# A change to a kernel

A Trainium2 kernel in raw Bass. Each change is traced through the code before it is run; then its result is given, and at the end why.

## The inputs

The reference program's inputs, by name, type and shape:

~~~text
x: float32 [4, 2048, 512]
ctx_1024: float32 [4, 154, 512]
g_xattn: float32 [1]
g_ffn: float32 [1]
L0_xattn_Wq: float32 [512, 512]
L0_xattn_Wk: float32 [512, 512]
L0_xattn_Wv: float32 [512, 512]
L0_xattn_Wo: float32 [512, 512]
L0_ffn_W_r: float32 [512, 512]
L0_ffn_W_k: float32 [512, 512]
L0_ffn_W_v: float32 [512, 512]
L0_ffn_mu_r: float32 [512]
L0_ffn_mu_k: float32 [512]
~~~

## The kernel

This version passes the check below. Parts that the changes do not touch are left out, as marked.

~~~python
from contextlib import ExitStack
import concourse.bass as bass
from concourse import mybir
F32 = mybir.dt.float32
F32R = mybir.dt.float32r
F16 = mybir.dt.float16
ALU = mybir.AluOpType
ACT = mybir.ActivationFunctionType
AX = mybir.AxisListType
HI, LO = 0, 1
PRODUCTS = ((HI, HI), (HI, LO), (LO, HI))
def flamingo_block(nc, x, ctx_tokens, g_xattn, g_ffn, Wq, Wk, Wv, Wo, W_r, W_k, W_v, mu_r, mu_k, out):
    B, T, D = x.shape
    S = ctx_tokens.shape[1]
    H = 16
    DH = D // H
    P = 128
    C = D // P
    G = H // 4
    N = 512
    TT = N // P
    BLOCKS = B * T // N
    PER_BATCH = T // N
# ... lines 24 to 27 left out
    assert D == C * P == 512 and DH == 32 and C == G == TT and P < S <= P + TAIL and T % N == 0 and B == 4
# ... lines 29 to 34 left out
    with ExitStack() as ctx:
        def sb(name, shape, dt):
            return ctx.enter_context(nc.sbuf_tensor(name, shape, dt))
        def psum(name):
            return ctx.enter_context(nc.psum_tensor(name, [P, 512], F32))
        def sem(name):
            return ctx.enter_context(nc.semaphore(name))
# ... lines 42 to 48 stand in the diff
        buf4 = sb("buf4", [P, 2, C, N], F32R)
        k_all = sb("k_all", [P, G, S], F32R)
# ... lines 51 to 56 left out
        xa = sb("xa", [P, TT, D], F32)
        x1 = sb("x1", [P, TT, D], F32)
        pq = sb("pq", [P, 5, 2, N], F16)
        place = sb("place", [P, 7, N], F32)
        mm = sb("mm", [P, TT, P], F32)
        mT = sb("mT", [P, N], F32R)
# ... lines 63 to 67 left out
        flag = sb("flag", [P, BLOCKS], F32)
        carry = sb("carry", [P, C], F32)
        mu = sb("mu", [P, 2, C], F32)
# ... lines 71 to 75 left out
        rstd = sb("rstd", [P, 2, TT], F32)
        nm = sb("nm", [P, 2, TT], F32)
# ... lines 78 to 90 stand in the diff
        ident_ready, heads_ready, tails_ready, mask_ready, consts_ready = (
            sem(n) for n in ("ident_ready", "heads_ready", "tails_ready", "mask_ready", "consts_ready"))
# ... lines 93 to 119 left out
        q_done, q_hi, q_copied, q_lo = sem("q_done"), sem("q_hi"), sem("q_copied"), sem("q_lo")
        max_done = sem("max_done")
        reduced = sem("reduced")
        mT_done, mT_ready = sem("mT_done"), sem("mT_ready")
# ... lines 124 to 129 left out
        wo_done, x1_ready = sem("wo_done"), sem("x1_ready")
        x2_done, x2_ready = sem("x2_done"), sem("x2_ready")
        x2_first, carry_ready = sem("x2_first"), sem("carry_ready")
# ... lines 133 to 139 stand in the diff
        score_bank = [s_bank[n % 4] for _ in range(G) for n in range(5)]
        ROUNDS = [[(g, t) for t in range(3)] for g in range(3)] + [[(g, 3) for g in range(3)], [(3, t) for t in range(3)], [(3, 3)]]
        MAX_UNITS = 4 * len(ROUNDS)
# ... lines 143 to 152 stand in the diff
        late = ((Wo, WoT), (W_k, WkT2), (W_r, WrT), (W_v, WvT2))
        weights = early + late
# ... lines 155 to 159 left out
        def w_bank(u):
            return g_bank[u % 2]
        def nat_place(u):
            return u % 8 if u < EARLY_UNITS else u % 4
        def nat(u):
            at = nat_place(u)
            return x1[:, at, :] if at < 4 else pq_nat[:, at - 4, :]
        def nat_loads(u):
            return sum(nat_place(v) == nat_place(u) for v in range(u + 1))
        ctx_nat = place[:, 0:2, :]
        ctx_bank = (o_bank, d_bank)
        TILES, COLUMN = (1, 2, 2), (0, 2 * P, 0)
        FIRST_TILE, FIRST_UNIT = (0, 1, 3), (0, G + 1, 2 * G + 3)
        KV_UNITS = 3 * G + 5
        v_stage = [pq[:, 0, :, :]] + [place[:, n, :].bitcast(F16).rearrange("p (s n) -> p s n", s=2) for n in (4, 5)]
# ... lines 175 to 182 stand in the diff
        @block.sync
        def _(sp):
            def load_weight(u):
                if u >= EARLY_UNITS:
                    sp.wait_ge(w_transposed, u - 3)
                elif u >= 8:
# ... lines 189 to 209 left out
            def load_xa(i, t):
                sp.dma_start(xa[:, t, :], x_tiles[i, t]).then_inc(xa_loaded[t], 16)
            def load_x1(i, t):
                sp.dma_start(x1[:, t, :], x_tiles[i, t]).then_inc(x1_loaded[t], 16)
            def load_keys(i):
                later(sp, scores_done, i * SCORE_UNITS)
                b = i // PER_BATCH
                sp.dma_start(k_all[:, :, 0:P].bitcast(F32), k_scratch[b, :, HI, :, :]).then_inc(k_loaded, 16)
                sp.dma_start(k_all[:, :, P:S].bitcast(F32), kt_scratch[:, HI, :, bass.ds(b * TAIL + OVER, S - P)]).then_inc(k_loaded, 16)
                sp.dma_start(k_low[:, :, :].bitcast(F32), k_scratch[b, :, LO, :, :]).then_inc(k_loaded, 16)
# ... lines 220 to 229 left out
            def store_out(i, t):
                sp.wait_ge(out_ready, i * TT + t + 1)
                sp.dma_start(out_tiles[i, t], x1[:, t, :] if t < TT - 1 else kept).then_inc(out_stored[t], 16)
            def keep_x1(i):
                later(sp, out_stored[TT - 1], 16 * i)
                sp.wait_ge(xn2_ready, (i + 1) * TT)
                sp.dma_start(kept, x1[:, TT - 1, :]).then_inc(x1_kept, 16)
# ... lines 237 to 241 left out
            for n, m in enumerate((mu_r, mu_k)):
                sp.dma_start(mu[:, n, :], m.rearrange("(c p) -> p c", p=P), allow_slow_non_contiguous=True).then_inc(small_loaded, 16)
# ... lines 244 to 257 left out
            load_values(0)
            store_kv(2)
# ... lines 260 to 271 stand in the diff
                    sp.wait_ge(x1_kept, 16 * i)
                    load_x1(i, TT - 1)
# ... lines 274 to 297 left out
            with sp.Fori(1, BLOCKS - 1) as i:
                step(i, True, True)
            step(BLOCKS - 1, True, False)
            for t in range(TT):
                store_out(BLOCKS - 1, t)
            for t in range(TT):
                sp.wait_ge(out_stored[t], 16 * BLOCKS)
        @block.gpsimd
        def _(pool):
# ... lines 307 to 334 left out
            link(nc.gpsimd.memset(flag[:, 0:BLOCKS:PER_BATCH], 0.0))
# ... lines 336 to 339 left out
            def norm(which, i, t):
                n = i * TT + t + 1
                pool.wait_ge(mean_ready[which], 2 * n)
                nc.gpsimd.tensor_tensor(ve[:, which, t:t + 1], mv[:, which, t, 1:2], eps[:, :], ALU.add).then_inc(var_eps_ready[which], 1)
                pool.wait_ge(var_eps_ready[which], n)
                nc.gpsimd.tensor_tensor(rstd[:, which, t:t + 1], ve[:, which, t:t + 1], minus_half[:, :], ALU.pow).then_inc(rstd_ready[which], 1)
                pool.wait_ge(rstd_ready[which], n)
                nc.gpsimd.tensor_tensor(nb[:, which, t:t + 1], nm[:, which, t:t + 1], rstd[:, which, t:t + 1], ALU.mult).then_inc(norm_ready[which], 1)
            def first_column(i):
                later(pool, r_done, i * TT)
                later(pool, carry_ready, i)
                nc.gpsimd.tensor_tensor(x2[:, :, 0], carry[:, :], flag[:, bass.ds(i, 1)].to_broadcast([P, C]), ALU.mult).then_inc(x2_first, 1)
            def difference(i, c):
                if c == 0:
                    pool.wait_ge(x2_ready, i * TT + TT)
                    pool.wait_ge(x2_first, i + 1)
# ... lines 356 to 367 stand in the diff
            def k2_square(i, c):
                pool.wait_ge(relu_ready, i * C + c + 1)
                nc.gpsimd.tensor_tensor(k2[c % 2], k2[c % 2], k2[c % 2], ALU.mult).then_inc(k2_ready, 1)
            def k2_low(i, c):
                pool.wait_ge(k2_hi, i * C + c + 1)
                nc.gpsimd.tensor_tensor(buf1[:, LO, c, :], k2[c % 2], buf1[:, HI, c, :].bitcast(F32), ALU.subtract).then_inc(k2_lo, 1)
            def attn_low(i, g):
                pool.wait_ge(attn_hi, i * G + g + 1)
                nc.gpsimd.tensor_tensor(buf3[:, LO, g, :], attn32, buf3[:, HI, g, :].bitcast(F32), ALU.subtract).then_inc(attn_lo, 1)
            def output(i, t):
                if t == TT - 1:
                    pool.wait_ge(x1_kept, 16 * (i + 1))
# ... lines 380 to 396 stand in the diff
                q_low(0, g)
# ... lines 398 to 424 stand in the diff
                    output(i - 1, TT - 1)
            step(0, False, True)
# ... lines 427 to 433 stand in the diff
        def _(act):
            def high(dst, src, done):
                nc.scalar.activation(dst, src, ACT.Copy).then_inc(done, 1)
            def weight_high(u):
                act.wait_ge(w_transposed, u + 1)
                dst = weights[u // C][1][:, HI, :, P * (u % C):P * (u % C) + P]
                src = w_bank(u)[:, :].rearrange("p (c n) -> p c n", c=C)
                if u // C in gate_of:
                    act.wait_ge(dve_small, 3)
                    nc.scalar.activation(dst, src, ACT.Copy, scale=gate_of[u // C]).then_inc(w_hi, 1)
                else:
                    high(dst, src, w_hi)
            def ctx_high(item):
                for m in range(TILES[item]):
# ... lines 448 to 451 left out
                    high(buf3[:, HI, :, col:col + P], ctx_bank[m][:, :].rearrange("p (c n) -> p c n", c=C), ctx_hi)
            def keys_high(item):
                width = P * TILES[item]
                for g in range(G):
# ... lines 456 to 459 left out
                    high(buf4[:, HI, g, COLUMN[item]:COLUMN[item] + width], s_bank[u % 3][:, 0:width], kv_hi)
            def values_high(item):
                for m in range(TILES[item]):
                    u = FIRST_UNIT[item] + G + m
                    act.wait_ge(kv_done, u + 1)
                    if item == 0:
                        act.wait_ge(mask_ready, 1)
                        nc.scalar.activation(v_place(0, 0)[:, HI, :], s_bank[u % 3][:, :], ACT.Copy, scale=mask[:, :]).then_inc(kv_hi, 1)
# ... lines 468 to 479 left out
            def norm1(i, t):
                act.wait_ge(norm_ready[0], i * TT + t + 1)
                nc.scalar.activation(xa[:, t, :], xa[:, t, :], ACT.Identity, bias=nb[:, 0, t:t + 1],
                                     scale=rstd[:, 0, t:t + 1]).then_inc(xn1_ready, 1)
# ... lines 484 to 489 left out
            for t in range(TT):
                norm1(0, t)
            values_high(2)
            def norm2(i, t, pre):
                if t >= 2:
                    act.wait_ge(x2_done, i * TT + t - 1)
                elif pre:
                    act.wait_ge(xT_done, (i + 1) * TT + t + 1)
                act.wait_ge(norm_ready[1], i * TT + t + 1)
                nc.scalar.activation(xn2[t % 2], x1[:, t, :], ACT.Identity, bias=nb[:, 1, t:t + 1],
                                     scale=rstd[:, 1, t:t + 1]).then_inc(xn2_ready, 1)
            def xT_high(i, t):
# ... lines 502 to 517 stand in the diff
            def exps(i, g, n):
                m = 5 * g + n
                bank = score_bank[m]
                act.wait_ge(scores_done, i * SCORE_UNITS + m + 1)
                later(act, av_done, i * G + g)
                nc.scalar.activation(pq[:, n, HI, :], bank[:, :], ACT.Exp, scale=SCALE).then_inc(p_hi, 1)
                nc.scalar.activation(bank[:, :], bank[:, :], ACT.Exp, scale=SCALE).then_inc(p_full, 1)
            def tanh_r(i, t):
                act.wait_ge(r_done, i * TT + t + 1)
                if t >= 2:
# ... lines 528 to 534 stand in the diff
                high(buf3[:, HI, g, :], attn32, attn_hi)
            def x2_copy(i, t):
                act.wait_ge(x2_done, i * TT + t + 1)
                later(act, r_done, i * TT)
                nc.scalar.activation(x2[:, :, 1 + P * t:1 + P * t + P],
# ... lines 540 to 550 stand in the diff
            act.wait_ge(kv_done, KV_UNITS)
# ... lines 552 to 555 left out
            for g in range(G):
                q_split(0, g, False)
            def step(i, ffn, pre):
# ... lines 559 to 575 stand in the diff
                if ffn:
                    k2_high(i - 1, 2)
                    tanh_r(i - 1, 0)
                    k2_high(i - 1, 3)
# ... lines 580 to 582 left out
                for g in range(1, G):
                    exps(i, g, 0)
# ... lines 585 to 591 stand in the diff
                    exps(i, g, 4)
                    if ffn:
                        tanh_r(i - 1, g)
                    else:
# ... lines 596 to 602 stand in the diff
                        xT_high(i + 1, t)
                if not ffn:
                    for u in late_units(1 + G):
# ... lines 606 to 637 stand in the diff
        @block.vector
        def _(dve):
            def low(dst, src, hi, done):
                nc.vector.tensor_tensor(dst, src, hi.bitcast(F32), ALU.subtract).then_inc(done, 1)
            dve.wait_ge(heads_ready, 1)
            nc.vector.tensor_copy(negsel[:, :, :].rearrange("p g n -> p (g n)"), place[:, 6, :]).then_inc(dve_small, 1)
            def weight_low(units):
                for u in units:
                    dve.wait_ge(w_hi, u + 1)
                    wT, cols = weights[u // C][1], slice(P * (u % C), P * (u % C) + P)
                    src = w_bank(u)[:, :].rearrange("p (c n) -> p c n", c=C)
                    if u // C in gate_of:
                        nc.vector.scalar_tensor_tensor(wT[:, LO, :, cols], src, gate_of[u // C], wT[:, HI, :, cols].bitcast(F32),
                                                       ALU.mult, ALU.subtract).then_inc(w_lo, 1)
                    else:
                        low(wT[:, LO, :, cols], src, wT[:, HI, :, cols], w_lo)
            def ctx_low(item):
                for m in range(TILES[item]):
                    cols = slice(COLUMN[item] + P * m, COLUMN[item] + P * m + P)
                    dve.wait_ge(ctx_hi, FIRST_TILE[item] + m + 1)
                    low(buf3[:, LO, :, cols], ctx_bank[m][:, :].rearrange("p (c n) -> p c n", c=C), buf3[:, HI, :, cols], ctx_lo)
            def keys_low(item):
                cols = slice(COLUMN[item], COLUMN[item] + P * TILES[item])
                for g in range(G):
                    u = FIRST_UNIT[item] + g
                    dve.wait_ge(kv_hi, u + 1)
                    low(buf4[:, LO, g, cols], s_bank[u % 3][:, 0:P * TILES[item]], buf4[:, HI, g, cols], kv_lo)
            def values_low(item):
                for m in range(TILES[item]):
                    u, v = FIRST_UNIT[item] + G + m, v_place(item, m)
                    dve.wait_ge(kv_hi, u + 1)
                    if item == 0:
                        nc.vector.scalar_tensor_tensor(v[:, LO, :], s_bank[u % 3][:, :], mask[:, :], v[:, HI, :],
                                                       ALU.mult, ALU.subtract).then_inc(kv_lo, 1)
                    else:
                        nc.vector.tensor_tensor(v[:, LO, :], s_bank[u % 3][:, :], v[:, HI, :], ALU.subtract).then_inc(kv_lo, 1)
            def moments(which, i, t, src):
                nc.vector.bn_stats(stats[:, which, t, :], src).then_inc(bn_ready[which], 1)
                dve.wait_ge(bn_ready[which], i * TT + t + 1)
                nc.vector.tensor_scalar(nm[:, which, t:t + 1], stats[:, which, t, 1:2], stats[:, which, t, 4:5], -0.5,
                                        ALU.add, ALU.mult).then_inc(mean_ready[which], 1)
                nc.vector.bn_aggr(mv[:, which, t, :], stats[:, which, t, :]).then_inc(mean_ready[which], 1)
            def moments1(i, t):
                dve.wait_ge(xa_loaded[t], 16 * (i + 1))
                moments(0, i, t, xa[:, t, :])
# ... lines 683 to 686 left out
            nc.vector.reduce_max(mask[:, :], tail_rows[:, :], AX.X).then_inc(mask_ready, 1)
# ... lines 688 to 696 left out
            for t in range(2, TT):
                moments1(0, t)
            values_low(2)
            dve.wait_ge(gates_ready, 1)
            nc.vector.tensor_scalar(gate[:, 2:3], gate_tanh[:, 0:1], 1.0, None, ALU.mult).then_inc(dve_small, 1)
            nc.vector.tensor_scalar(gate[:, 3:4], gate_tanh[:, 1:2], 0.5, None, ALU.mult).then_inc(dve_small, 1)
# ... lines 703 to 705 left out
            def xT_low(i, t):
                dve.wait_ge(xT_hi, i * TT + t + 1)
                cols = slice(P * t, P * t + P)
                src = xT_bank[t][:, :].rearrange("p (c n) -> p c n", c=C)
                nc.vector.tensor_tensor(xnT[:, LO, :, cols], src, xnT[:, HI, :, cols].bitcast(F32), ALU.subtract).then_inc(xT_lo, 1)
            def reduce_max(i, r, heads=range(4)):
                (g, t), pairs = ROUNDS[r][0], len(ROUNDS[r])
                for j in heads:
                    if r == j == 0:
                        later(dve, mT_done, i)
                    dve.wait_ge(max_done, i * MAX_UNITS + 4 * r + j + 1)
                    scores = s_bank[j][:, 0:S * pairs].rearrange("p (n s) -> p n s", n=pairs)
                    column = TAIL * j + g
                    maxima = mm[:, t:t + pairs, column] if ROUNDS[r][-1][1] > t else mm[:, t, column:column + pairs]
                    nc.vector.reduce_max(maxima, scores, AX.X).then_inc(reduced, 1)
            def p_low(i, g, n):
                dve.wait_ge(p_full, i * SCORE_UNITS + 5 * g + n + 1)
                nc.vector.tensor_tensor(pq[:, n, LO, :], score_bank[5 * g + n][:, :], pq[:, n, HI, :], ALU.subtract).then_inc(p_lo, 1)
            def attend(i, g):
                n = i * G + g + 1
                dve.wait_ge(av_done, n)
# ... lines 727 to 733 stand in the diff
                dve.wait_ge(recip_ready, n)
                nc.vector.transpose(attn32, recip[:, :, None].to_broadcast([P, N // 32, 32])).then_inc(recip_spread, 1)
                dve.wait_ge(recip_spread, n)
                nc.vector.tensor_tensor(attn32, o_bank[:, :], attn32, ALU.mult).then_inc(attn32_ready, 1)
            def k_relu(i, c):
                dve.wait_ge(k_done, i * C + c + 1)
# ... lines 740 to 746 stand in the diff
                dve.wait_ge(v_done, i * TT + t + 1)
                nc.vector.scalar_tensor_tensor(th[t % 2], th[t % 2], 1.0, V_BANK[loop][t][:, :], ALU.add, ALU.mult).then_inc(u_ready, 1)
            def residual(i, t, pre):
                dve.wait_ge(x1_loaded[t], 16 * (i + 1))
                dve.wait_ge(wo_done, i * TT + t + 1)
                nc.vector.tensor_tensor(x1[:, t, :], WO_BANK[pre][t][:, :], x1[:, t, :], ALU.add).then_inc(x1_ready, 1)
                dve.wait_ge(x1_ready, i * TT + t + 1)
                moments(1, i, t, x1[:, t, :])
            def keep_carry(i):
# ... lines 756 to 780 stand in the diff
                reduce_max(0, r)
            def step(i, ffn, pre):
                reduce_max(i, 4)
                if ffn:
                    k_relu(i - 1, 0)
                else:
# ... lines 787 to 800 stand in the diff
                    xr_low(i - 1, 3)
                p_low(i, 0, 2)
                p_low(i, 0, 3)
                if ffn:
                    k_relu(i - 1, 3)
# ... lines 806 to 811 stand in the diff
                    p_low(i, g, 1)
                    if ffn and g == 2:
                        gated(i - 1, 1, pre)
                    if pre and g == 3:
                        xT_low(i + 1, 0)
                    p_low(i, g, 2)
                    p_low(i, g, 3)
                    p_low(i, g, 4)
                    if ffn and g != 2:
# ... lines 821 to 829 stand in the diff
                if not ffn:
                    weight_low(late_units(1 + G))
# ... lines 832 to 875 stand in the diff
                for c in range(chunks):
                    if before:
                        before(c)
                    for n, (s, m) in enumerate(PRODUCTS):
                        ins = nc.tensor.matmul(dst, stationary(s, c), moving(m, c), start=(c, n) == (0, 0),
                                               stop=(c, n) == (chunks - 1, len(PRODUCTS) - 1))
                return ins
            def transposed(dst, tiles):
                for n, tile in enumerate(tiles):
                    ins = nc.tensor.transpose(dst[:, P * n:P * n + P], tile, ident[:, :])
# ... lines 886 to 890 left out
            def weights_transposed(units):
                for u in units:
                    pe.wait_ge(nat_loaded[nat_place(u)], 16 * nat_loads(u))
                    if EARLY_UNITS <= u < EARLY_UNITS + 2:
                        pe.wait_ge(q_copied, G)
                    elif u >= 2:
                        pe.wait_ge(w_lo, u - 1)
                    transposed(w_bank(u), [nat(u)[:, cols(c)] for c in range(C)]).then_inc(w_transposed, 1)
            def ctx_transposes(item):
                pe.wait_ge(ctx_loaded, 16 * (B, B + 2, B + 4)[item])
                later(pe, ctx_lo, FIRST_TILE[item])
                for m in range(TILES[item]):
                    transposed(ctx_bank[m], [ctx_nat[:, m, cols(c)] for c in range(C)]).then_inc(ctx_transposed, 1)
            def keys(item):
                first, width = COLUMN[item], P * TILES[item]
                pe.wait_ge(ctx_lo, FIRST_TILE[item] + TILES[item])
                for g in range(G):
                    u = FIRST_UNIT[item] + g
                    later(pe, kv_lo, u - 2)
                    product(s_bank[u % 3][:, 0:width], lambda s, c: buf1[:, s, c, cols(g)],
                            lambda m, c: buf3[:, m, c, first:first + width], C).then_inc(kv_done, 1)
# ... lines 912 to 930 left out
            def xT(i, t, loop):
# ... lines 932 to 936 left out
                transposed(xT_bank[t], [xa[:, t, cols(c)] for c in range(C)]).then_inc(xT_done, 1)
            def maxima(i, r):
                if r == 0:
                    pe.wait_ge(k_loaded, 16 * K_LOADS * (i + 1))
                    later(pe, p_lo, i * SCORE_UNITS)
                    pe.wait_ge(xT_lo, (i + 1) * TT)
                else:
                    pe.wait_ge(reduced, i * MAX_UNITS + 4 * r)
                pe.wait_ge(q_hi, i * G + ROUNDS[r][-1][0] + 1)
                for n, (g, t) in enumerate(ROUNDS[r]):
                    for j in range(4):
                        ins = nc.tensor.matmul(s_bank[j][:, S * n:S * n + S], buf4[rows(j), HI, g, cols(t)], k_all[rows(j), g, :],
                                               start=True, stop=True)
                        if n == len(ROUNDS[r]) - 1:
                            ins.then_inc(max_done, 1)
            def query(i, g, loop, before=None):
                if not loop:
                    later(pe, q_copied, g - 1)
                product(Q_BANK[loop][g][:, :], lambda s, c: WqT[:, s, c, cols(g)], lambda m, c: xnT[:, m, c, :], C,
                        before).then_inc(q_done, 1)
# ... lines 957 to 960 left out
            def head_scores(i, g):
                if g:
                    pe.wait_ge(p_lo, i * SCORE_UNITS + 5 * g)
                pe.wait_ge(q_lo, i * G + g + 1)
# ... lines 965 to 968 left out
                if g == 0:
                    pe.wait_ge(mT_ready, i + 1)
# ... lines 971 to 979 left out
            def values(i, g, pre):
                pe.wait_ge(p_lo, i * SCORE_UNITS + 5 * g + 5)
                later(pe, attn32_ready, i * G + g)
                if g == 0:
                    pe.wait_ge(v_loaded, 16 * V_LOADS * (i + 1))
                    later(pe, x2_ready, i * TT)
                elif g == G - 1 and pre:
                    pe.wait_ge(xT_lo, (i + 1) * TT + 1)
                for n in range(2):
                    for k, (s, q) in enumerate(PRODUCTS):
                        for j in range(4):
                            v = v_main[:, s, DH * (4 * g + j):DH * (4 * g + j + 1)] if n == 0 else v_tail[:, s, g, j, :]
                            nc.tensor.matmul(o_bank[rows(j), :], v, pq[:, 4 if n else j, q, :],
                                             start=(n, k) == (0, 0), stop=(n, k) == (1, 2))
                for n in range(2):
                    for q in (HI, LO):
                        for j in range(4):
                            one = ones_main[:, :] if n == 0 else ones_tail[:, j, :]
                            ins = nc.tensor.matmul(d_bank[rows(j), :], one, pq[:, 4 if n else j, q, :],
                                                   start=(n, q) == (0, HI), stop=(n, q) == (1, LO))
                ins.then_inc(av_done, 1)
            def project(i, t, pre, before=None):
                def whole(c):
                    if before:
                        before(c)
                    if t == 0:
                        pe.wait_ge(attn_lo, i * G + c + 1)
# ... lines 1007 to 1013 stand in the diff
            def x2_transposed(i, t):
                pe.wait_ge(xn2_ready, i * TT + t + 1)
                if t < 2:
                    pe.wait_ge(attn32_ready, (i + 1) * G)
                else:
                    pe.wait_ge(x2_ready, i * TT + t - 1)
                transposed(x2_bank[t], [xn2[t % 2][:, cols(c)] for c in range(C)]).then_inc(x2_done, 1)
            def ffn_k(i, c, queries=True, before=None):
                if c >= 2:
                    pe.wait_ge(relu_ready, i * C + c - 1)
                elif c == 1 and queries:
                    pe.wait_ge(q_copied, (i + 1) * G + 4)
# ... lines 1026 to 1032 stand in the diff
                ins.then_inc(k_done, 1)
            def ffn_r(i, t):
                if t < 2:
                    pe.wait_ge(relu_ready, i * C + t + 3)
# ... lines 1037 to 1044 stand in the diff
                    pe.wait_ge(k2_lo, (i + 1) * C)
                if t == TT - 1 and loop:
                    pe.wait_ge(x1_ready, (i + 2) * TT)
                else:
                    pe.wait_ge(th_ready, i * TT + t + 1)
                product(V_BANK[loop][t][:, :], lambda s, c: buf1[:, s, c, cols(t)], lambda m, c: WvT2[:, m, c, :], C,
                        before).then_inc(v_done, 1)
            def at(chunk, what):
                return lambda c: what() if c == chunk else None
# ... lines 1054 to 1058 left out
            query(0, 0, False)
            query(0, 1, False, at(1, lambda: maxima(0, 0)))
            query(0, 2, False, at(1, lambda: maxima(0, 1)))
            query(0, 3, False, at(1, lambda: maxima(0, 2)))
            maxima(0, 3)
            def step(i, ffn, pre):
                if ffn:
                    ffn_k(i - 1, 0, before=at(2, lambda: maxima(i, 4)))
                    ffn_k(i - 1, 1, before=at(1, lambda: maxima(i, 5)))
                    maxima_transposed(i)
                    ffn_k(i - 1, 2, before=at(2, lambda: head_scores(i, 0)))
                else:
                    maxima(i, 4)
                    weights_transposed(late_units(0))
                    maxima(i, 5)
# ... lines 1074 to 1092 left out
                if ffn:
                    ffn_v(i - 1, 1, pre)
# ... lines 1095 to 1106 left out
                if ffn:
                    ffn_v(i - 1, 2, pre)
# ... lines 1109 to 1117 left out
                if pre:
                    pe.wait_ge(xT_lo, (i + 2) * TT)
                    if ffn:
                        pe.wait_ge(th_ready, i * TT)
                    query(i + 1, 0, True)
# ... lines 1123 to 1147 stand in the diff
                    ffn_v(i - 1, 3, pre)
                    for t in range(TT):
                        project(i, t, pre)
                    for t in range(TT):
                        x2_transposed(i, t)
            step(0, False, True)
            with pe.Fori(1, BLOCKS - 1) as i:
                step(i, True, True)
            step(BLOCKS - 1, True, False)
            pe.wait_ge(x1_ready, BLOCKS * TT)
            for c in range(C):
                ffn_k(BLOCKS - 1, c, queries=False)
            for t in (0, 1):
                ffn_r(BLOCKS - 1, t)
            for t in (0, 1):
                ffn_v(BLOCKS - 1, t, False)
            for t in (2, 3):
                ffn_r(BLOCKS - 1, t)
            for t in (2, 3):
                ffn_v(BLOCKS - 1, t, False)
# ... lines 1168 to 1182 left out
~~~

## The check

Each version is built for the chip and then run in the instruction-level simulator with its race detector on. The run must end, and the outputs must be finite and agree with the reference within bounds. A version can fail by a data race, a semaphore race, a deadlock, NaN or inf, wrong values, a read of memory that it has not written, or a refusal by the build. The simulator fills memory that was never written with NaN and refuses most reads of bytes that still belong to an earlier tile. The race detector takes semaphore waits and drains, with what follows from them, as order. Queue order serves between TensorE's matmuls and transposes, except in the row-tile case below; on another engine it does not order a compute instruction's write after an earlier compute instruction's read, whatever the distance. It also counts as data races, when nothing orders them, two engines on one PSUM bank and 32-partition quadrant, reads included; two matmuls from different row tiles of one tiling mode into one bank and quadrant; and two Pool instructions in which different Q7 cores both read or both write the same 16 partitions, the cores being counted from each operand's start partition. A wait on an engine's compute instruction covers its earlier compute instructions. Most reads of SBUF or PSUM bytes last written under another tensor's name are refused, padding included.

## Change 1, to the kernel above

~~~diff
--- before.py
+++ after.py
@@ -42,7 +42,7 @@
         WqT, WoT, WrT, WkT2, WvT2 = (sb(n, [P, 2, C, D], F32R) for n in ("WqT", "WoT", "WrT", "WkT2", "WvT2"))
         xnT = sb("xnT", [P, 2, C, N], F32R)
         buf1 = sb("buf1", [P, 2, C, N], F32R)
-        with nc.sbuf_tensor("x2", [P, C, N + 1], F32) as x2:
+        with nc.sbuf_tensor("x2_before", [P, C * N - 2 * C], F32), nc.sbuf_tensor("x2", [P, C, N + 1], F32) as x2:
             pass
         buf2 = sb("buf2", [P, 2, C, N], F32R)
         buf3 = sb("buf3", [P, 2, C, N], F32R)
@@ -78,13 +78,12 @@
         nb = sb("nb", [P, 2, TT], F32)
         eps = sb("eps", [P, 1], F32)
         recip = sb("recip", [P, N // 32], F32)
-        attn32, kept, xk_last = place[:, 4, :], place[:, 5, :], place[:, 6, :]
+        attn32, kept = place[:, 4, :], place[:, 5, :]
         th = (place[:, 2, :], place[:, 3, :])
         k2 = (place[:, 0, :], place[:, 1, :])
         xn2 = (xa[:, 0, :], xa[:, 1, :])
         q32 = (xa[:, 2, :], xa[:, 3, :], xa[:, 2, :], xa[:, 3, :])
         diff = (th[0], attn32, xa[:, 0, :], xa[:, 1, :])
-        xk32 = (k2[0], k2[1], xa[:, 2, :], xk_last)
         s_bank = [psum(f"s_bank{n}") for n in range(4)]
         o_bank, d_bank = psum("o_bank"), psum("d_bank")
         g_bank = [psum(f"g_bank{n}") for n in range(2)]
@@ -133,7 +132,7 @@
         diff_ready = sem("diff_ready")
         xk_mixed, xk_hi = sem("xk_mixed"), sem("xk_hi")
         xr_mixed, xr_hi = sem("xr_mixed"), sem("xr_hi")
-        xk_lo, xr_lo = ([sem(n + "_lo12"), sem(n + "_lo03")] for n in ("xk", "xr"))
+        xk_lo, xr_lo = sem("xk_lo"), sem("xr_lo")
         k_done, relu_ready, k2_ready, k2_hi, k2_lo = (sem(n) for n in ("k_done", "relu_ready", "k2_ready", "k2_hi", "k2_lo"))
         r_done, th_ready, v_done, u_ready, out_ready = (sem(n) for n in ("r_done", "th_ready", "v_done", "u_ready", "out_ready"))
         SCORE_UNITS = G * 5
@@ -143,10 +142,12 @@
         xT_bank = [d_bank, s_bank[1], s_bank[2], s_bank[3]]
         x2_bank = [(o_bank, d_bank)[t % 2] for t in range(TT)]
         mT_bank = o_bank
+        xk_bank = [(o_bank, d_bank)[c % 2] for c in range(C)]
+        xr_bank = [(d_bank, o_bank)[c % 2] for c in range(C)]
         K_BANK = [g_bank[n] for n in (0, 1, 0, 1)]
         R_BANK = [g_bank[n] for n in (0, 1, 0, 1)]
         V_BANK = {True: [g_bank[n] for n in (0, 1, 0, 0)], False: [g_bank[n] for n in (0, 1, 0, 1)]}
-        WO_BANK = {True: [g_bank[n] for n in (1, 0, 1, 0)], False: [g_bank[n] for n in (0, 1, 0, 1)]}
+        WO_BANK = {True: [g_bank[n] for n in (0, 1, 0, 1)], False: [g_bank[n] for n in (0, 1, 0, 1)]}
         Q_BANK = {True: [g_bank[n] for n in (1, 0, 1, 1)], False: [g_bank[n] for n in (1, 0, 1, 0)]}
         K_LOADS, V_LOADS = 7, 5
         early = ((Wk, buf1), (Wv, buf2), (Wq, WqT))
@@ -175,8 +176,6 @@
         def v_place(item, m):
             return v_stage[m + (item > 0)]
         block = ctx.enter_context(nc.Block())
-        def wait_lo(eng, pair, i, c):
-            later(eng, pair[c in (0, 3)], 2 * i + 1 + c // 2)
         def later(eng, semaphore, value):
             if not isinstance(value, int) or value > 0:
                 eng.wait_ge(semaphore, value)
@@ -260,12 +259,10 @@
             def step(i, ffn, pre):
                 if pre:
                     sp.wait_ge(xT_done, (i + 1) * TT)
-                    wait_lo(sp, xk_lo, i - 1, 2)
                     sp.wait_ge(q_lo, (i + 1) * G)
                     load_xa(i + 1, 2)
                     load_xa(i + 1, 3)
-                    wait_lo(sp, xr_lo, i - 1, 2)
-                    wait_lo(sp, xr_lo, i - 1, 3)
+                    later(sp, xr_mixed, i * C)
                     load_xa(i + 1, 1)
                     load_xa(i + 1, 0)
                 if ffn:
@@ -356,12 +353,6 @@
                 elif c == 1:
                     pool.wait_ge(attn_hi, (i + 1) * G)
                 nc.gpsimd.tensor_tensor(diff[c], x2[:, c, 1:N + 1], x2[:, c, 0:N], ALU.subtract).then_inc(diff_ready, 1)
-            def mix_low(i, dst, c, src, hi_ready, lo_ready):
-                pool.wait_ge(hi_ready, i * C + c + 1)
-                nc.gpsimd.tensor_tensor(dst[:, LO, c, :], src[c], dst[:, HI, c, :].bitcast(F32), ALU.subtract).then_inc(lo_ready[0], 1)
-            def xr_low(i, c):
-                pool.wait_ge(xr_mixed, (i + 1) * C)
-                mix_low(i, buf2, c, diff, xr_hi, xr_lo)
             def q_low(i, g):
                 pool.wait_ge(q_copied, i * G + g + 1)
                 nc.gpsimd.tensor_tensor(buf4[:, LO, g, :], q32[g], buf4[:, HI, g, :].bitcast(F32), ALU.subtract).then_inc(q_lo, 1)
@@ -380,17 +371,10 @@
                 pool.wait_ge(u_ready, i * TT + t + 1)
                 rows = x1[:, t, :] if t < TT - 1 else kept
                 nc.gpsimd.tensor_tensor(rows, th[t % 2], rows, ALU.add).then_inc(out_ready, 1)
-            def k2_and_xr(i):
-                k2_square(i, 0)
-                k2_low(i, 0)
-                k2_square(i, 1)
-                xr_low(i, 1)
-                k2_low(i, 1)
-                xr_low(i, 2)
-                k2_square(i, 2)
-                k2_low(i, 2)
-                k2_square(i, 3)
-                k2_low(i, 3)
+            def k2_parts(i):
+                for c in range(C):
+                    k2_square(i, c)
+                    k2_low(i, c)
             for t in range(TT):
                 norm(0, 0, t)
             for g in range(G):
@@ -398,27 +382,26 @@
             pool.wait_ge(kv_done, KV_UNITS)
             def step(i, ffn, pre):
                 if ffn:
-                    k2_and_xr(i - 1)
+                    k2_parts(i - 1)
+                if pre:
+                    norm(0, i + 1, 0)
+                    norm(0, i + 1, 1)
                 for g in range(1, G):
                     attn_low(i, g - 1)
                     if ffn:
                         output(i - 1, g - 1)
                     if pre:
-                        for t in ((0, 1), (2, 3), ())[g - 1]:
+                        for t in ((2, 3), (), ())[g - 1]:
                             norm(0, i + 1, t)
                 attn_low(i, G - 1)
                 if pre:
-                    q_low(i + 1, 0)
-                    q_low(i + 1, 1)
+                    for g in range(G - 1):
+                        q_low(i + 1, g)
                 for t in range(TT):
                     norm(1, i, t)
-                if pre:
-                    q_low(i + 1, 2)
                 first_column(i)
                 for c in range(C):
                     difference(i, c)
-                for c in (1, 2):
-                    mix_low(i, buf3, c, xk32, xk_hi, xk_lo)
                 if pre:
                     q_low(i + 1, 3)
                 if ffn:
@@ -427,7 +410,7 @@
             with pool.Fori(1, BLOCKS - 1) as i:
                 step(i, True, True)
             step(BLOCKS - 1, True, False)
-            k2_and_xr(BLOCKS - 1)
+            k2_parts(BLOCKS - 1)
             for t in range(TT):
                 output(BLOCKS - 1, t)
         @block.scalar
@@ -502,16 +485,20 @@
                 act.wait_ge(xT_done, i * TT + t + 1)
                 later(act, q_done, i * G)
                 high(xnT[:, HI, :, P * t:P * t + P], xT_bank[t][:, :].rearrange("p (c n) -> p c n", c=C), xT_hi)
-            def q_split(i, g, loop):
+            def q_high(i, g, loop):
                 act.wait_ge(q_done, i * G + g + 1)
                 if loop:
                     act.wait_ge(scores_done, i * SCORE_UNITS)
                 high(buf4[:, HI, g, :], Q_BANK[loop][g][:, :], q_hi)
+            def q_copy(i, g, loop):
                 if g < 2:
                     act.wait_ge(xT_done, i * TT + g + 3)
                 else:
                     act.wait_ge(q_lo, i * G + g - 1)
                 nc.scalar.activation(q32[g], Q_BANK[loop][g][:, :], ACT.Copy).then_inc(q_copied, 1)
+            def q_split(i, g, loop):
+                q_high(i, g, loop)
+                q_copy(i, g, loop)
             def k2_high(i, c):
                 act.wait_ge(k2_ready, i * C + c + 1)
                 high(buf1[:, HI, c, :], k2[c % 2], k2_hi)
@@ -528,7 +515,7 @@
                     act.wait_ge(out_ready, i * TT + t - 1)
                 else:
                     act.wait_ge(k2_lo, i * C + 1)
-                    wait_lo(act, xr_lo, i, 0)
+                    act.wait_ge(xr_mixed, i * C + 1)
                 nc.scalar.activation(th[t % 2], R_BANK[t][:, :], ACT.Tanh, scale=0.5).then_inc(th_ready, 1)
             def attn_high(i, g):
                 act.wait_ge(attn32_ready, i * G + g + 1)
@@ -540,11 +527,11 @@
                                      x2_bank[t][:, :].rearrange("p (c n) -> p c n", c=C), ACT.Copy).then_inc(x2_ready, 1)
             def mix_high(i, dst, c, src, mixed_ready, hi_ready):
                 act.wait_ge(mixed_ready, i * C + c + 1)
-                high(dst[:, HI, c, :], src[c], hi_ready)
+                high(dst[:, HI, c, :], src[c][:, :], hi_ready)
             def xr_high(i, c):
-                mix_high(i, buf2, c, diff, xr_mixed, xr_hi)
+                mix_high(i, buf2, c, xr_bank, xr_mixed, xr_hi)
             def xk_high(i, c):
-                mix_high(i, buf3, c, xk32, xk_mixed, xk_hi)
+                mix_high(i, buf3, c, xk_bank, xk_mixed, xk_hi)
             def mT_copy(i):
                 act.wait_ge(mT_done, i + 1)
                 high(mT[:, :], mT_bank[:, :], mT_ready)
@@ -559,17 +546,18 @@
                 if not ffn:
                     for u in late_units(0):
                         weight_high(u)
+                else:
+                    xr_high(i - 1, 0)
                 mT_copy(i)
                 if ffn:
                     k2_high(i - 1, 0)
-                    xr_high(i - 1, 0)
                     xr_high(i - 1, 1)
                 exps(i, 0, 0)
                 exps(i, 0, 1)
                 if ffn:
                     xr_high(i - 1, 2)
+                    k2_high(i - 1, 1)
                     xr_high(i - 1, 3)
-                    k2_high(i - 1, 1)
                 exps(i, 0, 2)
                 exps(i, 0, 3)
                 exps(i, 0, 4)
@@ -585,7 +573,6 @@
                     exps(i, g, 1)
                     attn_high(i, g - 1)
                     if pre and g == 3:
-                        norm1(i + 1, 3)
                         xT_high(i + 1, 0)
                     exps(i, g, 2)
                     exps(i, g, 3)
@@ -596,7 +583,7 @@
                         for u in late_units(1 + g):
                             weight_high(u)
                     if pre:
-                        for t in ((0, 1), (2,), ())[g - 1]:
+                        for t in ((0, 1), (2, 3), ())[g - 1]:
                             norm1(i + 1, t)
                 if pre:
                     for t in range(1, TT):
@@ -606,32 +593,26 @@
                         weight_high(u)
                 attn_high(i, G - 1)
                 if pre:
-                    q_split(i + 1, 0, True)
-                    q_split(i + 1, 1, True)
-                norm2(i, 0, pre)
-                norm2(i, 1, pre)
-                x2_copy(i, 0)
-                norm2(i, 2, pre)
-                x2_copy(i, 1)
-                x2_copy(i, 2)
-                norm2(i, 3, pre)
-                if pre:
-                    q_split(i + 1, 2, True)
-                x2_copy(i, 3)
+                    for g in range(G - 1):
+                        q_split(i + 1, g, True)
+                for t in range(TT):
+                    norm2(i, t, pre)
+                    x2_copy(i, t)
                 xk_high(i, 0)
+                if pre:
+                    q_high(i + 1, 3, True)
                 xk_high(i, 1)
                 if pre:
-                    q_split(i + 1, 3, True)
+                    q_copy(i + 1, 3, True)
                 xk_high(i, 2)
                 xk_high(i, 3)
             step(0, False, True)
             with act.Fori(1, BLOCKS - 1) as i:
                 step(i, True, True)
             step(BLOCKS - 1, True, False)
-            k2_high(BLOCKS - 1, 0)
             for c in range(C):
                 xr_high(BLOCKS - 1, c)
-            for c in range(1, C):
+            for c in range(C):
                 k2_high(BLOCKS - 1, c)
             for t in range(TT):
                 tanh_r(BLOCKS - 1, t)
@@ -727,7 +708,7 @@
                 if g:
                     dve.wait_ge(attn_lo, i * G + g)
                 else:
-                    wait_lo(dve, xr_lo, i - 1, 1)
+                    later(dve, xr_mixed, i * C)
                 nc.vector.transpose(attn32, d_bank[:, :]).then_inc(d_turned, 1)
                 dve.wait_ge(d_turned, n)
                 nc.vector.reciprocal(recip[:, :], attn32.rearrange("p (q r) -> p q r", r=32)[:, :, 0]).then_inc(recip_ready, 1)
@@ -740,7 +721,7 @@
                 if c >= 2:
                     dve.wait_ge(k2_lo, i * C + c - 1)
                 else:
-                    wait_lo(dve, xk_lo, i, c)
+                    later(dve, k2_lo, i * C)
                 nc.vector.tensor_scalar(k2[c % 2], K_BANK[c][:, :], 0.0, None, ALU.max).then_inc(relu_ready, 1)
             def gated(i, t, loop):
                 dve.wait_ge(th_ready, i * TT + t + 1)
@@ -756,25 +737,28 @@
                 dve.wait_ge(x2_ready, (i + 1) * TT)
                 dve.wait_ge(x2_first, i + 1)
                 nc.vector.tensor_copy(carry[:, :], x2[:, :, N]).then_inc(carry_ready, 1)
-            def mix_k(i, c, pre):
+            def mix_k(i, c):
                 dve.wait_ge(diff_ready, i * C + c + 1)
+                if c >= 2:
+                    dve.wait_ge(xk_lo, i * C + c - 1)
+                nc.vector.scalar_tensor_tensor(xk_bank[c][:, :], diff[c], mu[:, 1, c:c + 1], x2[:, c, 0:N], ALU.mult, ALU.add).then_inc(xk_mixed, 1)
+            def mix_r(i, c, queries=True):
                 if c == 0:
-                    later(dve, k2_lo, i * C)
-                elif c == 2 and pre:
-                    dve.wait_ge(q_lo, (i + 1) * G + 3)
-                nc.vector.scalar_tensor_tensor(xk32[c], diff[c], mu[:, 1, c:c + 1], x2[:, c, 0:N], ALU.mult, ALU.add).then_inc(xk_mixed, 1)
-            def mix_r(i, c):
-                dve.wait_ge(xk_mixed, i * C + c + 1)
-                nc.vector.scalar_tensor_tensor(diff[c], diff[c], mu[:, 0, c:c + 1], x2[:, c, 0:N], ALU.mult, ALU.add).then_inc(xr_mixed, 1)
+                    dve.wait_ge(xk_lo, (i + 1) * C)
+                elif c >= 2:
+                    dve.wait_ge(xr_lo, i * C + c - 1)
+                elif queries:
+                    dve.wait_ge(mT_ready, i + 2)
+                nc.vector.scalar_tensor_tensor(xr_bank[c][:, :], diff[c], mu[:, 0, c:c + 1], x2[:, c, 0:N], ALU.mult, ALU.add).then_inc(xr_mixed, 1)
             def mix_low(i, dst, c, src, hi_ready, lo_ready):
                 dve.wait_ge(hi_ready, i * C + c + 1)
-                low(dst[:, LO, c, :], src[c], dst[:, HI, c, :], lo_ready[1])
+                low(dst[:, LO, c, :], src[c][:, :], dst[:, HI, c, :], lo_ready)
             def xr_low(i, c):
-                dve.wait_ge(xr_mixed, (i + 1) * C)
-                dve.wait_ge(carry_ready, i + 1)
-                mix_low(i, buf2, c, diff, xr_hi, xr_lo)
+                if c < C - 1:
+                    dve.wait_ge(xr_mixed, i * C + c + 2)
+                mix_low(i, buf2, c, xr_bank, xr_hi, xr_lo)
             def xk_low(i, c):
-                mix_low(i, buf3, c, xk32, xk_hi, xk_lo)
+                mix_low(i, buf3, c, xk_bank, xk_hi, xk_lo)
             for t in range(TT):
                 xT_low(0, t)
             for r in range(4):
@@ -787,14 +771,15 @@
                     weight_low(late_units(0))
                 reduce_max(i, 5)
                 if ffn:
-                    mix_r(i - 1, 0)
+                    k_relu(i - 1, 1)
                     mix_r(i - 1, 1)
-                    k_relu(i - 1, 1)
+                    xr_low(i - 1, 0)
                     mix_r(i - 1, 2)
+                    xr_low(i - 1, 1)
+                p_low(i, 0, 0)
+                if ffn:
                     mix_r(i - 1, 3)
-                p_low(i, 0, 0)
-                if ffn:
-                    xr_low(i - 1, 0)
+                    xr_low(i - 1, 2)
                 p_low(i, 0, 1)
                 if ffn:
                     k_relu(i - 1, 2)
@@ -806,6 +791,9 @@
                 p_low(i, 0, 4)
                 if not ffn:
                     weight_low(late_units(1))
+                if pre:
+                    moments1(i + 1, 0)
+                    moments1(i + 1, 1)
                 for g in range(1, G):
                     attend(i, g - 1)
                     p_low(i, g, 0)
@@ -821,9 +809,9 @@
                         gated(i - 1, g - 1, pre)
                     if not ffn:
                         weight_low(late_units(1 + g))
-                    if pre:
-                        for t in ((0, 1), (2, 3), ())[g - 1]:
-                            moments1(i + 1, t)
+                    if pre and g == 1:
+                        moments1(i + 1, 2)
+                        moments1(i + 1, 3)
                 if pre:
                     for t in range(1, TT):
                         xT_low(i + 1, t)
@@ -832,44 +820,46 @@
                 attend(i, G - 1)
                 if pre:
                     reduce_max(i + 1, 0)
-                    reduce_max(i + 1, 1, (0, 1))
+                    reduce_max(i + 1, 1)
+                    reduce_max(i + 1, 2)
                 elif ffn:
                     gated(i - 1, TT - 1, pre)
                 residual(i, 0, pre)
                 if pre:
-                    reduce_max(i + 1, 1, (2, 3))
-                for t in range(1, TT):
-                    residual(i, t, pre)
-                if pre:
-                    reduce_max(i + 1, 2)
-                    if ffn:
-                        gated(i - 1, TT - 1, pre)
                     reduce_max(i + 1, 3, (0, 1))
-                mix_k(i, 0, pre)
-                if pre:
-                    reduce_max(i + 1, 3, (2,))
-                mix_k(i, 1, pre)
-                if pre:
-                    reduce_max(i + 1, 3, (3,))
-                mix_k(i, 2, pre)
+                residual(i, 1, pre)
+                if pre:
+                    reduce_max(i + 1, 3, (2, 3))
+                residual(i, 2, pre)
+                residual(i, 3, pre)
+                if pre and ffn:
+                    gated(i - 1, TT - 1, pre)
+                mix_k(i, 0)
+                mix_k(i, 1)
                 xk_low(i, 0)
-                mix_k(i, 3, pre)
+                mix_k(i, 2)
+                xk_low(i, 1)
+                mix_k(i, 3)
+                xk_low(i, 2)
+                keep_carry(i)
                 xk_low(i, 3)
-                keep_carry(i)
+                mix_r(i, 0)
             step(0, False, True)
             with dve.Fori(1, BLOCKS - 1) as i:
                 step(i, True, True)
             step(BLOCKS - 1, True, False)
-            k_relu(BLOCKS - 1, 0)
+            last = BLOCKS - 1
+            mix_r(last, 1, False)
+            xr_low(last, 0)
+            mix_r(last, 2)
+            xr_low(last, 1)
+            mix_r(last, 3)
+            xr_low(last, 2)
+            xr_low(last, 3)
             for c in range(C):
-                mix_r(BLOCKS - 1, c)
-            k_relu(BLOCKS - 1, 1)
-            xr_low(BLOCKS - 1, 0)
-            xr_low(BLOCKS - 1, 3)
-            k_relu(BLOCKS - 1, 2)
-            k_relu(BLOCKS - 1, 3)
+                k_relu(last, c)
             for t in range(TT):
-                gated(BLOCKS - 1, t, False)
+                gated(last, t, False)
         @block.tensor
         def _(pe):
             def product(dst, stationary, moving, chunks, before=None):
@@ -1007,7 +997,7 @@
                 if t >= 2:
                     pe.wait_ge(x1_ready, i * TT + t - 1)
                 elif pre:
-                    pe.wait_ge(q_copied, (i + 1) * G + t + 1)
+                    pe.wait_ge(q_copied, (i + 1) * G + t + 2)
                 else:
                     pe.wait_ge(u_ready, i * TT + t - 1)
                 product(WO_BANK[pre][t][:, :], lambda s, c: buf3[:, s, c, cols(t)], lambda m, c: WoT[:, m, c, :], C, whole).then_inc(wo_done, 1)
@@ -1026,7 +1016,7 @@
                 for e in range(C):
                     if before:
                         before(e)
-                    wait_lo(pe, xk_lo, i, e)
+                    pe.wait_ge(xk_lo, i * C + e + 1)
                     for n, (s, m) in enumerate(PRODUCTS):
                         ins = nc.tensor.matmul(K_BANK[c][:, :], WkT2[:, s, e, cols(c)], buf3[:, m, e, :],
                                                start=(e, n) == (0, 0), stop=(e, n) == (C - 1, len(PRODUCTS) - 1))
@@ -1037,8 +1027,7 @@
                 else:
                     pe.wait_ge(u_ready, i * TT + t - 1)
                 if t == 0:
-                    wait_lo(pe, xr_lo, i, 2)
-                    wait_lo(pe, xr_lo, i, 3)
+                    pe.wait_ge(xr_lo, (i + 1) * C)
                 product(R_BANK[t][:, :], lambda s, c: buf2[:, s, c, cols(t)], lambda m, c: WrT[:, m, c, :], C).then_inc(r_done, 1)
             def ffn_v(i, t, loop, before=None):
                 if t == 0:
@@ -1123,25 +1112,20 @@
                     if ffn:
                         pe.wait_ge(u_ready, i * TT - 1)
                     query(i + 1, 1, True, at(2, lambda: maxima(i + 1, 0)))
-                    project(i, 0, pre, at(2, lambda: maxima(i + 1, 1)))
+                    pe.wait_ge(q_copied, (i + 1) * G + 1)
+                    query(i + 1, 2, True, at(3, lambda: maxima(i + 1, 1)))
+                    project(i, 0, pre, at(3, lambda: maxima(i + 1, 2)))
                     project(i, 1, pre)
-                    project(i, 2, pre)
+                    project(i, 2, pre, at(0, lambda: maxima(i + 1, 3)))
                     x2_transposed(i, 0)
                     project(i, 3, pre)
                     x2_transposed(i, 1)
-                    pe.wait_ge(x1_ready, i * TT + 3)
-                    query(i + 1, 2, True, at(1, lambda: x2_transposed(i, 2)))
-                    def beside(c):
-                        if c == 1:
-                            maxima(i + 1, 2)
-                            x2_transposed(i, 3)
                     if ffn:
-                        ffn_v(i - 1, 3, pre, beside)
+                        ffn_v(i - 1, 3, pre, at(2, lambda: x2_transposed(i, 2)))
                     else:
-                        pe.wait_ge(x1_ready, i * TT + 4)
-                        beside(1)
-                    pe.wait_ge(q_copied, (i + 1) * G + 3)
-                    query(i + 1, 3, True, at(1, lambda: maxima(i + 1, 3)))
+                        x2_transposed(i, 2)
+                    pe.wait_ge(x1_ready, i * TT + 4)
+                    query(i + 1, 3, True, at(2, lambda: x2_transposed(i, 3)))
                     if ffn:
                         pe.wait_ge(u_ready, i * TT)
                 else:
~~~

### Trace

1. Hunks in order:
   - `x2` is placed 8160 bytes past the start of `buf2`.
   - `xk_last` and `xk32` go; the mixes go to PSUM through `xk_bank` (o,d,o,d) and `xr_bank` (d,o,d,o).
   - `xk_lo` and `xr_lo` become single semaphores; `WO_BANK[True]` becomes g0,g1,g0,g1.
   - SP's `load_xa` waits change to `xr_mixed`.
   - Pool loses its `mix_low` work; norms and `q_low` are reordered.
   - ACT splits `q_split` and reorders `norm1`, `norm2`, `x2_copy`, `xr_high`, `k2_high`.
   - DVE changes `attend` and `k_relu` waits, rewrites the mixes and moves `moments1` and `reduce_max`.
   - PE changes the `project`, `ffn_k` and `ffn_r` waits and reorders queries, maxima, x2 transposes.

2. Overlay. `buf2` is 16384 bytes per partition, HI at 0..8192 and LO at 8192..16384. `x2_before` is 2040*4 = 8160 bytes, a multiple of 32. `x2` rows are 2052 bytes: row 0 at 8160..10212, row 1 to 12264, row 2 to 14316, row 3 to 16368. Even padded to 32 bytes it ends at 16384, so `buf3` is untouched. HI of c=3 covers `x2[0,0:8]`; LO of c covers the rest of row c and the first elements of row c+1.

3. Does `xr_low` overwrite unread `x2`? `xr_low(0)` clobbers rows 0 and 1[0:7], read by `mix_r(0)` and `mix_r(1)`; it waits `xr_mixed >= i*C + 2`. c=1 waits 3, c=2 waits 4. c=3 waits `xr_hi` 4, which ACT gave after `xr_mixed` 4. `xr_high(3)` also waits 4. The removed `carry_ready` wait guarded `keep_carry`, which reads `x2[:, :, N]`; `x2[0,N]` is at 10208, inside LO 0. DVE order gives `keep_carry`, `xk_low(3)`, `mix_r(0)`, so waiting on `mix_r(1)`'s increment covers that earlier read. Pool's `difference` reads are covered through `diff_ready`.

4. Does the next block's `x2` write meet old `buf2` reads? `x2_copy` and `first_column` wait `r_done` i*TT; `ffn_r` t=0 waited `xr_lo` (i+1)*C, and `xr_lo` implies `xr_hi`. At i=0 ACT and Pool wait `kv_done` KV_UNITS. All of `buf2` is rewritten by four `xr_high` and four `xr_low` before PE reads, so no byte keeps the name `x2`.

5. Mixing k in PSUM. `mix_k(0)` writes o_bank after `diff_ready`, which follows `x2_ready` (i+1)*TT, so x2 copies out of both banks are over. DVE order: k0(o), k1(d), low0, k2(o) waiting `xk_lo` 1, low1, k3(d) waiting 2, low2, carry, low3, r0(d) waiting 4. Each low waits `xk_hi`, so ACT's read precedes it and no two engines share a bank. `scalar_tensor_tensor` has fp32 SBUF inputs and fp32 PSUM output, within the Trainium skill's PSUM write rule; `low` takes one PSUM input.

6. Could `mT` on o_bank collide? `ffn_k(i-1,0)` waits `xk_lo` up to 4, so `maxima_transposed` follows `xk_low(2)`. `mix_r(i-1,1)` waits `mT_ready` (i-1)+2 = i+1, exactly `mT_copy(i)`. `mix_r(2)` waits `xr_lo` 1, `mix_r(3)` waits 2. `values(i,0)`, the next PE writer of both banks, waits `p_lo` 5, after DVE's `xr_low(3)` and so after ACT's `xr_high(3)`. The final `mix_r(last,1,False)` has no later `mT` to meet.

7. Is there a cycle at that point? ACT: xr_high0, mT_copy, k2_high0, xr_high1, exps 0, exps 1, xr_high2, k2_high1, xr_high3. DVE: k_relu1, r1, low0, r2, low1, p_low0, r3, low2, p_low1, k_relu2, low3. xr_high0 has its data from the preceding step; `mT_done` needs `reduce_max(i,5)`, before k_relu1. k2_high0 needs k_relu0 and Pool's square. low1 needs xr_high1, which needs only r1. r3 stands after p_low0, whose exponential precedes xr_high2. k2_high1 needs k_relu1, already issued. It resolves.

8. Diff buffers. They are no longer overwritten in place. `tanh_r(0)` waits `xr_mixed` i*C+1 for `th[0]`; `attend(i,0)` waits i*C for `attn32`; SP waits i*C before loading xa 1 and 0. xa 2 and 3 now hold only q32, and `q_lo` (i+1)*G covers that. `k_relu(c<2)` waits `k2_lo` i*C, which covers the remaining users of k2.

9. g_bank turns in a pre step: query0 g1, query1 g0, query2 g1 after `q_copied` +1, project0 g0 after +2, project1 g1 after +3, project2 g0 after `x1_ready` +1, project3 g1 after +2, ffn_v3 g0 after `x1_ready` (i+1)*TT, query3 g1 after +4, then `u_ready` i*TT before the next ffn_k0 on g0. ffn_k1 on g1 waits all q copies. From query2 on, every previous reader is named.

10. Order of maxima. Round 1 in query2 needs `q_hi` 2; round 2 in project0 needs 3, from `q_split(2)`, whose query is done; round 3 in project2 needs `x1_ready` 1 and `reduced` 12. DVE runs rounds 0, 1, 2, residual0, half of round 3, residual1, the other half, residual2, residual3. residual0 needs only project0. `q_copy(2)` waits `q_lo` +1, and Pool runs q_low0 right after `attn_low(3)`. No cycle.

11. Tail of a step. x2T0 needs norm2(0), hence residual0 and Pool's norm after q_low2; x2T2 in ffn_v3 needs `x2_ready` 1 and norm2(2); x2T3 in query3 needs `x2_ready` 2 and norm2(3), all ahead of ACT's xk_high0 and q_high3. gated(i-1,3) precedes mix_k0 and needs ffn_v3 only. xk_high1 after q_high3 waits on query3, which needs no mixed value.

12. Early norms. `moments1(i+1,0/1)` stand after p_low(i,0,4); their loads need `xr_mixed` i*C, already given. Pool's norm 0 and 1 follow k2_parts; norms 2 and 3 follow output(i-1,0), whose gated precedes moments1(2). ACT's norm1(3) comes at the end of g=2, before xT_high. SP lines 274 to 297 are left out, so waits between one step's stores and the next step's loads cannot be checked.

13. Last block: DVE runs r1, low0, r2, low1, r3, low2, low3, then relus; ACT runs all xr_high, then k2_high; Pool runs k2_parts. `ffn_r` waits `xr_lo` BLOCKS*C, a total of four per block. All agree.

14. No fault was found. The riskiest access is `xr_low` writing LO bytes under `x2` with `carry_ready` gone; `dve.wait_ge(xr_mixed, i * C + c + 2)` closes it. The forecast is a pass, with residual doubt in the left-out lines.

Verdict before the run: it passes the check (chance of passing: 85 in 100).

### Result

The version passed the check.

## Why change 1 passed

A near version failed with a data race:

~~~text
RaceCondition: Single-core race (core 0)
WRITE(buf3) without proper synchronization with prior op READ(x2) which is Pool instruction #76, but this WRITE is only synchronized with Pool instructions through #73.
Prior Instruction I-516 :  PL TensorTensor out=[dt.float32@xa_set+512:[[2048, 128], [1, 512]]] in=[dt.float32@x2_set+1540:[[2052, 128], [1, 512]], dt.float32@x2_set+1539:[[2052, 128], [1, 512]]] op=AluOpType.subtract  update:S[diff_ready]++1
Current Instruction I-1068 : ACT Activation wait:S[xk_mixed]>=1 out=[dt.float32r@buf3_set:[[4096, 128], [1, 512]]] in=[dt.float32@o_bank_set:[[512, 128], [1, 512]], 0, 1, 0] func=ActivationFunctionType.Copy  update:S[xk_hi]++1
~~~

From that version to this one:

~~~diff
--- before.py
+++ after.py
@@ -43,5 +43,5 @@
         xnT = sb("xnT", [P, 2, C, N], F32R)
         buf1 = sb("buf1", [P, 2, C, N], F32R)
-        with nc.sbuf_tensor("x2_before", [P, C * N - C], F32), nc.sbuf_tensor("x2", [P, C, N + 1], F32) as x2:
+        with nc.sbuf_tensor("x2_before", [P, C * N - 2 * C], F32), nc.sbuf_tensor("x2", [P, C, N + 1], F32) as x2:
             pass
         buf2 = sb("buf2", [P, 2, C, N], F32R)
~~~

The version holds because `x2`, laid over `buf2`, stays inside it. `buf2` has 2\*4\*512 floats, 16384 bytes per partition. `C * N - 2 * C` is 2040 floats, 8160 bytes, a multiple of 32; `x2` adds 4\*513\*4 = 8208 bytes and ends at 16368, or 16384 if padded to 32. `buf3` is not touched. Inside `buf2`, `xr_low` for c below 3 waits for the next mix through `dve.wait_ge(xr_mixed, i * C + c + 2)`.

The near version had `C * N - C`: 2044 floats, 8176 bytes. Unrounded, `x2` would end at exactly 16384, yet the message reports an overlap with `buf3`. The padding rule is therefore inferred: rounding 8176 up to 8192 puts the end at 16400, so the last four floats of row 3 lie on the first four of `buf3`.

The message names the pair. I-516 reads `x2_set+1539`, and 3\*513 = 1539, so it is `difference(i, 3)`. I-1068 writes `buf3` from `o_bank` on `xk_mixed` >= 1: `xk_high(0)`. That wait reaches only the first difference, Pool #73, not #76. The deciding rule is the check's: unordered accesses to shared bytes, at least one of them a write, are a race. The same overlap on a chip was not run.

The trace in hindsight. The forecast was right. Step 2 decided it: 8160, row ends 10212, 12264, 14316, 16368, and 16384 when padded all recount. The near version's message confirms that this boundary was the real danger; step 14 ranked `xr_low` above it.

False words: step 8, "xa 2 and 3 now hold only q32": they also hold the tiles of `load_xa(i + 1, 2)` and `load_xa(i + 1, 3)`. Step 10, "residual0 needs only project0": it also waits `x1_loaded[0]`. Step 11, "needs ffn_v3 only", is short rather than wrong: `gated` also waits `th_ready`, but PE has already waited for that same count before `query(i + 1, 0, True)`, ahead of ffn_v3. None changes the outcome.

Step 12 left SP's unprinted lines open; the pass settles them for the simulator.

To carry over. When a buffer is laid over another through a spacer tensor, add up the spacer rounded to the allocator's padding plus the overlaid tensor, and compare the end with the host buffer's end. If it runs over, look at what orders the neighbour's first writer after the last reader.
